# A change to a kernel

A Trainium2 kernel in raw Bass. Each change is traced through the code before it is run; then its result is given, and at the end why.

## The inputs

The reference program's inputs, by name, type and shape:

~~~text
x: float32 [16, 128, 128]
cond_1024: float32 [16, 128]
L0_cond_Wx: float32 [128, 512]
L0_cond_Wh: float32 [128, 512]
L0_cond_b: float32 [512]
L0_attn_W_theta: float32 [32, 128]
L0_attn_W_phi: float32 [32, 128]
L0_attn_W_g: float32 [128, 128]
L0_cond2_Wx: float32 [128, 512]
L0_cond2_Wh: float32 [128, 512]
L0_cond2_b: float32 [512]
L0_ffn_W1: float32 [128, 512]
L0_ffn_b1: float32 [512]
L0_ffn_W2: float32 [512, 128]
L0_ffn_b2: float32 [128]
~~~

## The kernel

This version passes the check below. Parts that the changes do not touch are left out, as marked.

~~~python
import math
from contextlib import ExitStack
import concourse.bass as bass
from concourse import mybir
def build(nc, x, cond, l1_wx, l1_wh, l1_b, w_theta, w_phi, w_g,
          l2_wx, l2_wh, l2_b, f_w1, f_b1, f_w2, f_b2, out):
    f32 = mybir.dt.float32
    bf16 = mybir.dt.bfloat16
    f16 = mybir.dt.float16
    ALU = mybir.AluOpType
    ACT = mybir.ActivationFunctionType
    NB, T, D = x.shape
    H = D
    LAT = w_theta.shape[0]
    P = 128
    CH = P // NB
    NCH = T // CH
    ITER = NCH // 2
    STEPS = 2 * CH
    NJ = f_w1.shape[1] // P
    FILL1 = [0, 4, 1, 2, 1, 4, 2, 4]
    FILL2 = [2, 2, 1, 2, 2, 2, 3, 3]
    GI, GF, GO, GG = range(4)
    SEEDED = [GG, GI, GO]
# ... lines 25 to 30 left out
    with ctx:
# ... lines 32 to 38 left out
        xT = sb("xT", [P, NCH + 1, P])
        x2T = sb("x2T", [P, NCH + 1, P])
# ... lines 41 to 43 left out
        ones = sb("ones", [P, P])
        wx = [sb(f"wx{n}", [P, 4 * H]) for n in (1, 2)]
        wh = [sb(f"wh{n}", [P, 4 * H]) for n in (1, 2)]
        bias = [sb(f"bias{n}", [P, 4 * H]) for n in (1, 2)]
# ... lines 48 to 67 left out
        w1 = sb("w1", [P, NJ * P])
        w2 = sb("w2", [P, NJ, D])
        b1 = sb("b1", [P, NJ])
# ... lines 71 to 74 left out
        h_hi = sb("h_hi", [P, STEPS, NB], f16)
        h_lo = sb("h_lo", [P, STEPS, NB], f16)
# ... lines 77 to 79 left out
        ring = sb("ring", [P, STEPS, NB])
        hist = sb("hist", [P, 2, P])
        hist_late = sb("hist_late", [P, NB, T - STEPS])
# ... lines 83 to 91 left out
        relu = sb("relu", [P, NJ, P])
        y_sb = sb("y_sb", [P, 2, D])
        fbank = [ps("fbank0"), ps("fbank1")]
        gbank, ibank, cell = ps("gbank"), ps("ibank"), ps("cell")
        bankU, bankV, bankY = ps("bankU"), ps("bankV"), ps("bankY")
        c_scan, tanhc = cell[:, 0:2 * NB], cell[:, 2 * NB:3 * NB]
# ... lines 98 to 102 left out
        def shared_cols(p, g):
            if g == GO:
                return bankV[:, (2 + p) * P:(3 + p) * P]
            return (gbank if g == GG else ibank)[:, p * P:(p + 1) * P]
        ident_ready = sem("ident_ready")
        weights2_loaded = sem("weights2_loaded")
# ... lines 109 to 124 left out
        rows_kept = sem("rows_kept")
# ... lines 126 to 137 left out
        o_done = [sem("o_done1"), sem("o_done2")]
        c_ready = [sem("c_ready1"), sem("c_ready2")]
        h_ready = [sem("h_ready1"), sem("h_ready2")]
        hi_ready = [sem("hi_ready1"), sem("hi_ready2")]
# ... lines 142 to 144 left out
        bias_spread = sem("bias_spread")
        seeds2_kept = sem("seeds2_kept")
        seeded = sem("seeded")
        rows_ready = sem("rows_ready")
# ... lines 149 to 161 left out
        x2_first = sem("x2_first")
# ... lines 163 to 165 left out
        x2_projected = sem("x2_projected")
        hidden_ready = sem("hidden_ready")
        relu_done = sem("relu_done")
# ... lines 169 to 171 left out
        y_stored = [sem("y_stored0"), sem("y_stored1")]
        block = ctx.enter_context(nc.Block())
        def gate_cols(g):
            return slice(g * H, (g + 1) * H)
        x_ctb = x.rearrange("b (c t) d -> c t b d", t=CH)
        out_tb = out.rearrange("b (c t) d -> c t b d", t=CH)
# ... lines 178 to 185 left out
        def part(layer, which, g):
            return wh_parts[layer][:, which, gate_cols(g)]
        def rest_of_first(g):
            nc.vector.scalar_tensor_tensor(out=part(0, 1, g), in0=wh[0][:, gate_cols(g)], scalar=w_unit(0),
# ... lines 190 to 197 left out
        def _(sp):
# ... lines 199 to 201 left out
            sp.dma_start(bias[0][0:1, :], l1_b.unsqueeze(0)).then_inc(bias1_loaded, 16)
# ... lines 203 to 205 left out
            def move_rows(c, slot):
                sp.wait_ge(rows_kept, c + 3 + (c == NCH - 1))
                sp.dma_start(rows_t[c * CH:(c + 1) * CH, :, :], rows[:, slot, :]).then_inc(rows_moved[slot], 16)
            for c in range(NCH):
                if c < NCH - 1:
                    sp.wait_ge(x_transposed, c + 1)
                    sp.dma_start(x_rows[:, c % 2, :], x_ctb[min(c + 2, NCH - 1)]).then_inc(rows_loaded[c % 2], 16)
                if c >= 1:
                    move_rows(c - 1, c % 2)
            move_rows(NCH - 1, 0)
            sp.sem_inc(y_stored[0], 16)
            sp.sem_inc(y_stored[1], 32)
# ... lines 218 to 221 left out
            def bring(i, half):
                c = i * 2 + half
                sp.wait_ge(y_ready, c)
                sp.dma_start(xres[:, half:half + 1, :], x2T[:, bass.ds(c, 1), :]).then_inc(xres_loaded[half], 16)
                sp.wait_ge(x2_projected, c)
                sp.dma_start(xin[:, 1 - half:2 - half, :], x2T[:, bass.ds(c + 1, 1), :]
                             ).then_inc(xin_loaded[1 - half], 16)
            def store(c, slot, count):
                sp.wait_ge(y_copied, count + 1)
                sp.dma_start(out_tb[c], y_sb[:, slot, :]).then_inc(y_stored[slot], 16)
            sp.dma_start(xres[:, 1, :], x2T[:, 1, :]).then_inc(xres_loaded[1], 16)
            store(0, 0, 2)
            with sp.Fori(1, ITER) as i:
# ... lines 235 to 237 left out
                sp.dma_start(out_tb[bass.ds(c1, 1)].rearrange("o t b d -> (o t) b d"), y_sb[:, 1, :]
                             ).then_inc(y_stored[1], 16)
# ... lines 240 to 242 left out
                sp.dma_start(out_tb[bass.ds(c2, 1)].rearrange("o t b d -> (o t) b d"), y_sb[:, 0, :]
                             ).then_inc(y_stored[0], 16)
            store(NCH - 1, 1, NCH + 1)
            for slot in range(2):
                sp.wait_ge(y_stored[slot], 16 * (NCH // 2 + 1 + slot))
        @block.gpsimd
        def _(pool):
            nc.gpsimd.memset(ident[:], 0.0).then_inc(ident_ready, 1)
            pool.wait_ge(ident_ready, 1)
            nc.gpsimd.affine_select(out=ident[:], in_=ident[:], compare_op=ALU.not_equal, fill=1.0, base=0,
                                    pattern=[[-1, P]], channel_multiplier=1).then_inc(ident_ready, 1)
            nc.gpsimd.memset(wtp[:], 0.0).then_inc(wtp_cleared, 1)
            pool.wait_ge(wtp_cleared, 1)
            pool.dma_start(wtp[0:LAT, 0, :], w_theta).then_inc(attn_w_loaded, 16)
            pool.dma_start(wtp[0:LAT, 1, :], w_phi).then_inc(attn_w_loaded, 16)
            pool.dma_start(wg_rows[:], w_g).then_inc(attn_w_loaded, 16)
            nc.gpsimd.memset(bias[1][:], 0.0).then_inc(bias2_cleared, 1)
            pool.wait_ge(bias2_cleared, 1)
            pool.dma_start(bias[1][0:1, :], l2_b.unsqueeze(0)).then_inc(weights2_loaded, 16)
            pool.dma_start(wx[1][:], l2_wx).then_inc(weights2_loaded, 16)
            pool.dma_start(wh[1][:], l2_wh).then_inc(wh2_loaded, 16)
            pool.dma_start(w1[:], f_w1).then_inc(weights2_loaded, 16)
            pool.dma_start(w2[:], f_w2.rearrange("(j p) d -> p j d", p=P)).then_inc(weights2_loaded, 16)
            pool.dma_start(b1[:], f_b1.rearrange("(j p) -> p j", p=P),
                           allow_slow_non_contiguous=True).then_inc(weights2_loaded, 16)
            pool.dma_start(b2[:], f_b2.unsqueeze(0).broadcast_to([P, D])).then_inc(weights2_loaded, 16)
            nc.gpsimd.memset(x2T[:, NCH, :], 0.0).then_inc(set2_ready, 1)
            nc.gpsimd.memset(rows[:, 0, :], 0.0).then_inc(rows_cleared, 1)
        UP_BANKS = [bankU, cell, gbank, fbank[0]]
        @block.tensor
        def _(pe):
            def gate_out(p, g):
                return fbank[p][:, 0:P] if g == GF else shared_cols(p, g)
            def step_out(p, t, g):
                return gate_out(p, g)[:, NB * t:NB * t + NB]
            def bias_gate(layer, p, g, start=False):
                return nc.tensor.matmul(gate_out(p, g), bias[layer][:, gate_cols(g)], ones[:],
                                        start=start or g == GF, stop=False, skip_group_check=True)
            def project_gate(layer, p, g, tile):
                return nc.tensor.matmul(gate_out(p, g), wx[layer][:, gate_cols(g)], tile,
                                        start=False, stop=False, skip_group_check=True)
            warm_four = warm_w[:].unsqueeze(1).broadcast_to([P, 4, P])
            warm_three = warm_w[:].unsqueeze(1).broadcast_to([P, 3, P])
            def keep_warm(n):
                for k in range(n):
                    nc.tensor.matmul(fbank[k % 2][:, :], warm_w[:], warm_four, start=True, stop=True)
            def fill(p, n):
                for _ in range(n):
                    nc.tensor.matmul(fbank[1 - p][:, P:4 * P], warm_w[:], warm_three, start=False, stop=True,
                                     skip_group_check=True)
            def initial(layer, g):
                return nc.tensor.matmul(step_out(0, 0, g), wh[layer][:, gate_cols(g)], h0[:], start=False,
                                        stop=True, skip_group_check=True)
# ... lines 296 to 302 stand in the diff
                        pe.wait_ge(seeded, after_seeds[g])
                    for part in parts:
                        last = nc.tensor.matmul(step_out(p, t, g), wh_parts[layer][:, part, gate_cols(g)],
                                                h[:, (s - 1) % STEPS, :],
                                                start=False, stop=True, skip_group_check=True)
                    return last
                pe.wait_ge(h_ready[layer], count)
                nc.tensor.matmul(step_out(p, t, GF), whf[layer][:], ring[:, (s - 1) % STEPS, :],
                                 start=False, stop=True, skip_group_check=True).then_inc(f_ready[layer], 1)
                pe.wait_ge(hi_ready[layer], count)
                passes(h_hi, GG, (0, 1))
                passes(h_hi, GI, (0,))
                pe.wait_ge(lo_ready[layer], count)
                passes(h_lo, GG, (0, 1)).then_inc(g_ready[layer], 1)
                passes(h_hi, GI, (1,))
# ... lines 318 to 323 stand in the diff
            pe.wait_ge(consts_ready, 1)
            keep_warm(7)
            fill(0, 1)
            pe.wait_ge(ident_ready, 2)
            pe.wait_ge(rows_loaded[0], 16)
            nc.tensor.transpose(bankU[:, 0:P], x_rows[:, 0, :], ident[:]).then_inc(x_transposed, 1)
            fill(0, 1)
            pe.wait_ge(cond_loaded, 16)
            nc.tensor.transpose(bankY[:, 0:NB], cond_rows[:], ident[0:NB, 0:NB]).then_inc(cond_transposed, 1)
            pe.wait_ge(consts_ready, 2)
            pe.wait_ge(bias1_loaded, 16)
            bias_gate(0, 0, GG, start=True)
            pe.wait_ge(wh1_loaded, 16)
            pe.wait_ge(h0_kept, 1)
            bias_gate(0, 0, GI, start=True)
            initial(0, GI)
            top_product(0, fbank[1][:, 0:P])
            initial(0, GG)
            pe.wait_ge(xT_kept, 1)
            pe.wait_ge(wx1_loaded, 16)
            project_gate(0, 0, GG, xT[:, 0, :]).then_inc(g_ready[0], 1)
            project_gate(0, 0, GI, xT[:, 0, :]).then_inc(i_ready[0], 1)
            nc.tensor.matmul(bankV[:, :], zeros[:, 0:P], warm_four, start=True, stop=True, skip_group_check=True)
            bias_gate(0, 0, GO)
            initial(0, GO)
            project_gate(0, 0, GO, xT[:, 0, :]).then_inc(o_ready[0], 1)
            bias_gate(0, 0, GF)
            project_gate(0, 0, GF, xT[:, 0, :]).then_inc(f_ready[0], 1)
# ... lines 352 to 359 left out
            def row_products(half, bank):
                nc.tensor.matmul(bank[:, 0:2 * D], ring[:, CH * half:CH * half + CH, :].rearrange("p t b -> p (t b)"),
                                 proj[:].rearrange("p a n -> p (a n)"), start=True, stop=True).then_inc(rows_ready, 1)
# ... lines 363 to 368 left out
            def rhs(i, p):
                return xT[:, bass.ds(i * 2 + (p + 1), 1), :].rearrange("p c n -> p (c n)")
            def beside1(i, s, first=False, last=False):
                p, t = s // CH, s % CH
                if t == 0:
                    pe.wait_ge(rows_loaded[1 - p], i * 16 + 16 * (p + 1))
                    nc.tensor.transpose(bankU[:, 0:P], x_rows[:, 1 - p, :], ident[:]).then_inc(x_transposed, 1)
                if s == 2 and first:
                    pe.wait_ge(rows_kept, 1)
                    pe.sem_inc(rows_ready, 1)
                if t == 0 and not (first and s == 0):
                    pe.wait_ge(rows_kept, i * 2 + (p + 1))
                    row_products(1 - p, bankY)
                if t == 0:
# ... lines 383 to 392 stand in the diff
                                     ).then_inc(queries_ready, 1)
                if t == 4:
                    pe.wait_ge(queries_kept, i * 2 + (p + 1))
                    pe.wait_ge(rows_kept, i * 2 + (p + 2))
                    score_products(0, ring[:, CH * (1 - p):CH * (2 - p), :].rearrange("p t b -> p (t b)"), 0, 2 * P
# ... lines 398 to 416 stand in the diff
                    early_attention(rows[:, p, D:2 * D], 0, 0, 2 * P)
            def seeds_before(c, t):
                return {1: {GG: c * 3 + 1, GI: c * 3 + 2}, 2: {GO: c * 3 + 3}}.get(t, {})
            for s in range(STEPS):
                if s == 1:
# ... lines 422 to 444 stand in the diff
            last_keys = ring[:, CH:STEPS, :].rearrange("p t b -> p (t b)")
            pe.wait_ge(h_ready[0], T)
            score_products(0, last_keys, 0, P).then_inc(scores_ready, 1)
            nc.tensor.matmul(bankU[:, D:2 * D], last_keys, proj[:, 1, :], start=True, stop=True
# ... lines 449 to 456 stand in the diff
            fill(1, 1)
            pe.wait_ge(x2_first, 1)
            project_gate(1, 0, GG, x2T[:, 0, :]).then_inc(g_ready[1], 1)
            project_gate(1, 0, GI, x2T[:, 0, :]).then_inc(i_ready[1], 1)
            project_gate(1, 0, GO, x2T[:, 0, :]).then_inc(o_ready[1], 1)
            project_gate(1, 0, GF, x2T[:, 0, :]).then_inc(f_ready[1], 1)
            pe.sem_inc(x2_projected, 1)
            pe.wait_ge(parts_ready[1], PARTS[1])
            def outer_pair(q):
                if q >= 1:
                    pe.wait_ge(p_kept, q)
                for k in range(2):
                    last = nc.tensor.matmul(bankU[:, P * k:P * k + P],
                                            rows_t[:, 2 * q + k, 0:D], rows_t[:, 2 * q + k, D:2 * D],
                                            start=True, stop=True)
                last.then_inc(outer_ready, 1)
            LATE = T - STEPS
            def attend_pair(q):
                pe.wait_ge(p_kept, q + 1)
                if q >= 1:
                    pe.wait_ge(x2_done, q)
                for k in range(2):
                    last = nc.tensor.matmul(bankY[:, LATE * k:LATE * k + LATE],
                                            p_batch[:, 2 * q + k, :],
                                            hist_late[:, 2 * q + k, :], start=True, stop=True)
                last.then_inc(late_attn_ready, 1)
            def ffn_up(half, j, bank=bankU):
                return nc.tensor.matmul(bank[:, P * j:P * j + P],
                                        w1[:, j * P:j * P + P],
                                        ring[:, CH * half:CH * half + CH, :].rearrange("p t b -> p (t b)"),
                                        start=True, stop=True)
            def ffn_down(j):
                return nc.tensor.matmul(bankY[:, 0:D], relu[:, j, :], w2[:, j, :], start=False, stop=(j == NJ - 1))
# ... lines 490 to 500 stand in the diff
                    score_products(0, last_keys, P, P)
                    score_products(P, hist[:, 0, :], P, P).then_inc(scores_ready, 1)
                if s == 1:
                    pe.wait_ge(rows0_kept, 1)
                    pe.wait_ge(scores_kept, NCH + 2)
                    fill(0, 2)
                    pe.wait_ge(o_done[1], 2)
                    early_attention(rows[:, 0, D:2 * D], 0, P, P)
                    early_attention(rows0[:], P, P, P).then_inc(early_attn_ready, 1)
                if s == 2:
                    pe.wait_ge(rows_moved[1], 16 * (ITER + 1))
# ... lines 512 to 547 stand in the diff
                    pe.wait_ge(relu_done, 4 + 2)
                    ffn_down(0)
                    ffn_down(1)
                if s == 15:
                    pe.wait_ge(relu_done, 4 + 4)
                    ffn_down(2)
                    ffn_down(3).then_inc(y_ready, 2)
            with pe.Fori(1, ITER) as i:
                for s in range(STEPS):
                    p, t = s // CH, s % CH
                    c = i * 2 + p
                    step(1, s, i * STEPS + s,
                         after_seeds={SEEDED[t - 1]: c * 3 + (3 * NCH + t)} if t in (1, 2, 3) else {})
                    if t == 0:
                        pe.wait_ge(y_copied, c + 1)
                        for j in range(2):
                            ffn_up(1 - p, j)
                    if t == 1:
                        for j in range(2, 4):
                            last = ffn_up(1 - p, j)
                        last.then_inc(hidden_ready, 1)
                    if t == 2:
                        pe.wait_ge(xres_loaded[1 - p], i * 16 + 16)
                        pe.wait_ge(y_copied, c + 1)
                        residual(xres[:, 1 - p, :])
                    if t == 4:
                        pe.wait_ge(relu_done, c * 4 + 2)
# ... lines 575 to 601 stand in the diff
                else:
                    pe.wait_ge(relu_act_done, 1 + j // 2)
                last = ffn_down(j)
            last.then_inc(y_ready, 1)
        @block.scalar
        def _(act):
            act.dma_start(wh[0][:], l1_wh).then_inc(wh1_loaded, 16)
            act.dma_start(wx[0][:], l1_wx).then_inc(wx1_loaded, 16)
            act.wait_ge(ident_ready, 2)
            nc.scalar.activation(warm[:], ident[:, 0:1], ACT.Sigmoid)
            act.wait_ge(x_transposed, 1)
            nc.scalar.mul(xT[:, 0, :], bankU[:, 0:P], Z_UNIT).then_inc(xT_kept, 1)
            act.wait_ge(cond_transposed, 1)
            nc.scalar.mul(h0[:], bankY[:, 0:NB], Z_UNIT).then_inc(h0_kept, 1)
            def high_parts(layer):
                nc.scalar.mul(wh_parts[layer][:, 0, :], wh[layer][:], w_unit(layer)).then_inc(parts_ready[layer], 1)
            def keep_proj(k):
# ... lines 619 to 623 left out
                else:
                    nc.scalar.mul(proj_at[:], bankY[:, 2 * P:3 * P], pair_back(0)).then_inc(rows_kept, 1)
            def set_layer2(s):
                if s == 4:
                    act.wait_ge(weights2_loaded, 96)
# ... lines 629 to 636 left out
                if s == 14:
                    nc.scalar.mul(whf[1][:], wh[1][:, gate_cols(GF)], w_unit(1)).then_inc(parts_ready[1], 1)
                if s == 15:
                    nc.scalar.mul(w1[:], w1[:], h_back(1)).then_inc(set2_ready, 1)
            def step(layer, s, n, first=False, opening=False):
                p, t = s // CH, s % CH
                n1 = n + 1
                if opening:
                    act.sem_inc(f_done[layer], 1)
                else:
                    act.wait_ge(f_ready[layer], n1)
                    nc.scalar.activation(fgate[:], fbank[p][:, NB * t:NB * t + NB],
                                         ACT.Sigmoid, scale=1.0 / Z_UNIT).then_inc(f_done[layer], 1)
                if first:
                    act.wait_ge(scale_made[0], SCALED - 2)
                    high_parts(0)
                act.wait_ge(g_ready[layer], n1)
                nc.scalar.activation(g_slots, shared_cols(p, GG)[:, NB * t:NB * t + NB],
                                     ACT.Tanh, scale=1.0 / Z_UNIT).then_inc(scan_inputs[layer], 1)
                act.wait_ge(i_ready[layer], n1)
                nc.scalar.activation(i_slots, shared_cols(p, GI)[:, NB * t:NB * t + NB],
                                     ACT.Sigmoid, scale=1.0 / Z_UNIT).then_inc(scan_inputs[layer], 1)
                act.wait_ge(o_ready[layer], n1)
                nc.scalar.activation(ogate[:], shared_cols(p, GO)[:, NB * t:NB * t + NB],
                                     ACT.Sigmoid, scale=1.0 / Z_UNIT).then_inc(o_done[layer], 1)
                act.wait_ge(c_ready[layer], n1)
                nc.scalar.activation(tanhc, c_psum, ACT.Tanh).then_inc(h_inputs[layer], 1)
            def keep_rows(slot, i, c, bank=bankY):
                act.wait_ge(rows_moved[slot], i * 16 + 16)
                act.wait_ge(rows_ready, c + 1)
                nc.scalar.copy(rows[:, slot, :], bank[:, 0:2 * D]).then_inc(rows_kept, 1)
            def keep_seeds(k):
                act.wait_ge(bias_spread, k + 1)
                nc.scalar.copy(seeds[0][:, k, :], shared_cols(1, SEEDED[k])).then_inc(seeded, 1)
            def seed(layer, p, kinds):
                for k in kinds:
# ... lines 673 to 682 stand in the diff
                if t < 2 and not (first and s < 2):
                    seed(int(last), p, ((0, 1), (2,))[t])
                if t == 1:
                    c = at(act, i * 2 + (p + 1))
                    act.wait_ge(x_transposed, i * 2 + (p + 2))
                    nc.scalar.mul(xT[:, bass.ds(c, 1), :].rearrange("p c n -> p (c n)"),
                                  bankU[:, 0:P], Z_UNIT).then_inc(xT_kept, 1)
                if t == 2 and s == 2 and first:
                    act.wait_ge(rows_cleared, 1)
                    nc.scalar.copy(same_batch[:].rearrange("p (c n) -> p c n", c=2),
                                   bankY[:, 3 * P:4 * P].unsqueeze(1).broadcast_to([P, 2, P])).then_inc(rows_kept, 1)
                elif t == 2:
                    keep_rows(p, i, i * 2 + p)
# ... lines 696 to 701 stand in the diff
                if s < 2:
                    keep_proj(s)
                set_layer2(s)
            with act.Fori(1, ITER - 1) as i:
                for s in range(STEPS):
                    step(0, s, i * STEPS + s)
                    beside1(i, s)
# ... lines 709 to 716 stand in the diff
            for s in range(STEPS):
                step(1, s, s, opening=s == 0)
# ... lines 719 to 725 stand in the diff
                    nc.scalar.copy(p_batch[:, 2 * q:2 * q + 2, :].rearrange("p a n -> p (a n)"),
                                   bankU[:, 0:2 * D]).then_inc(p_kept, 1)
            with act.Fori(1, ITER) as i:
                for s in range(STEPS):
                    step(1, s, i * STEPS + s)
                    if s % CH < 3:
                        seed(1, s // CH, (s % CH,))
            for j in (1, 3):
                act.wait_ge(hidden_ready, NCH + 1 + j)
                nc.scalar.activation(relu[:, j, :], UP_BANKS[j][:, P * j:P * j + P], ACT.Relu,
                                     bias=b1[:, j:j + 1]).then_inc(relu_act_done, 1)
        @block.vector
        def _(dve):
            nc.vector.memset(warm_w[:], 1.0).then_inc(consts_ready, 1)
            nc.vector.memset(bias[0][:], 0.0).then_inc(bias1_cleared, 1)
            nc.vector.memset(ones[:], Z_UNIT)
            nc.vector.memset(zeros[:], 0.0).then_inc(consts_ready, 1)
            nc.vector.memset(ring[:, CH:STEPS, :], 0.0).then_inc(ring_cleared, 1)
# ... lines 744 to 748 left out
            nc.vector.tensor_copy(batch_of[:].rearrange("p (t b) -> p t b", b=NB),
                                  ident[0:NB, 0:NB].unsqueeze(1).broadcast_to([NB, CH, NB])).then_inc(batch_ready, 1)
# ... lines 751 to 780 left out
            def fills_of(layer, made):
                dve.wait_ge(scale_made[layer], made)
                nc.vector.tensor_scalar(unit_fill[layer][:], ones[:, 0:NB], h_unit(layer), 1.0 / Z_UNIT,
# ... lines 784 to 789 left out
            top_of(0, fbank[1][:, 0:P])
# ... lines 791 to 794 left out
            nc.vector.tensor_scalar(whf[0][:], wh[0][:, gate_cols(GF)], w_unit(0), None,
                                    ALU.mult).then_inc(parts_ready[0], 1)
            dve.wait_ge(parts_ready[0], 2)
            rest_of_first(GG)
            def step(layer, s, n, first=False, opening=False):
                n1 = n + 1
                if not opening:
                    dve.wait_ge(f_done[layer], n1)
                    nc.vector.tensor_tensor(out=fc_slots, in0=fgate[:], in1=c_psum,
                                            op=ALU.mult).then_inc(scan_inputs[layer], 1)
                dve.wait_ge(scan_inputs[layer], n * 3 + 3)
                nc.vector.tensor_tensor_scan(out=c_scan, data0=scan_mul, data1=scan_add, initial=0.0,
                                             op0=ALU.mult, op1=ALU.add).then_inc(c_ready[layer], 1)
                if first:
                    rest_of_first(GI)
                dve.wait_ge(o_done[layer], n1)
                nc.vector.tensor_tensor(out=ogate_h[:], in0=ogate[:], in1=unit_fill[layer][:],
                                        op=ALU.mult).then_inc(h_inputs[layer], 1)
                dve.wait_ge(h_inputs[layer], n * 2 + 2)
                nc.vector.tensor_tensor(out=ring[:, s, :], in0=tanhc, in1=ogate_h[:],
                                        op=ALU.mult).then_inc(h_ready[layer], 1)
                nc.vector.tensor_tensor(out=h_hi[:, s, :], in0=tanhc, in1=ogate_h[:],
                                        op=ALU.mult).then_inc(hi_ready[layer], 1)
                dve.wait_ge(hi_ready[layer], n1)
                nc.vector.tensor_tensor(out=h_lo[:, s, :], in0=ring[:, s, :], in1=h_hi[:, s, :],
                                        op=ALU.subtract).then_inc(lo_ready[layer], 1)
                if first:
                    rest_of_first(GO)
# ... lines 823 to 825 left out
            def early_x2(c):
                dve.wait_ge(early_attn_ready, c + 1)
                nc.vector.scalar_tensor_tensor(out=x2T[:, c, :], in0=xT[:, c, :], scalar=1.0 / Z_UNIT,
                                               in1=bankV[:, P * c:P * c + P], op0=ALU.mult, op1=ALU.add
                                               ).then_inc(x2_first, 1)
            def beside1(i, s):
                p, t = s // CH, s % CH
# ... lines 833 to 835 left out
                if t == CH - 1:
                    kept = ring[:, CH * p:CH * p + CH, :]
                    if isinstance(i, int):
                        out = hist[:, p, :].rearrange("p (t b) -> p t b", b=NB)
                    else:
                        out = hist_late[:, :, bass.ds(i * STEPS + (p * CH - STEPS), CH)].rearrange("p b t -> p t b")
# ... lines 842 to 846 left out
            for s in range(STEPS):
                step(0, s, s, first=s == 0, opening=s == 0)
# ... lines 849 to 858 left out
                if s == 4:
                    top_of(1, bankU[:, 2 * P:3 * P])
# ... lines 861 to 872 left out
            with dve.Fori(1, ITER) as i:
                for s in range(STEPS):
                    step(0, s, i * STEPS + s)
                    beside1(i, s)
            dve.wait_ge(scores_ready, NCH + 1)
            keep_scores(P)
            dve.wait_ge(lo_ready[0], T)
# ... lines 880 to 882 left out
            def late_x2(q):
                dve.wait_ge(late_attn_ready, q + 1)
                nc.vector.scalar_tensor_tensor(out=late(x2T)[:, 2 * q:2 * q + 2],
                                               in0=late(xT)[:, 2 * q:2 * q + 2], scalar=1.0 / Z_UNIT,
                                               in1=bankY[:, 0:2 * (T - STEPS)].rearrange(
                                                   "p (b c t) -> p b c t", b=2, t=CH),
                                               op0=ALU.mult, op1=ALU.add).then_inc(x2_done, 1)
            def late(tile):
                return tile[:, 2:NCH, :].rearrange("p c (t b) -> p b c t", b=NB)
            dve.sem_inc(y_copied, 2)
            dve.sem_inc(relu_done, 4)
            def relu_block(j, bank=bankU):
                nc.vector.tensor_scalar(relu[:, j, :], bank[:, P * j:P * j + P],
                                        b1[:, j:j + 1], 0.0, ALU.add, ALU.max).then_inc(relu_done, 1)
            for s in range(STEPS):
                step(1, s, s, opening=s == 0)
                if s == 0:
                    dve.wait_ge(scores_ready, NCH + 2)
                    keep_scores(2 * P)
                if s == 1:
# ... lines 903 to 913 stand in the diff
                    dve.wait_ge(y_stored[0], 16)
                    dve.wait_ge(y_ready, 2)
                    nc.vector.tensor_tensor(out=y_sb[:, 0, :], in0=bankY[:, 0:D], in1=b2[:],
                                            op=ALU.add).then_inc(y_copied, 1)
            with dve.Fori(1, ITER) as i:
                for s in range(STEPS):
                    p, t = s // CH, s % CH
                    step(1, s, i * STEPS + s)
# ... lines 922 to 941 stand in the diff
        'L0_cond2_Wx', 'L0_cond2_Wh', 'L0_cond2_b', 'L0_ffn_W1', 'L0_ffn_b1', 'L0_ffn_W2', 'L0_ffn_b2']
def kernel(**inputs):
    import numpy as _np
    import concourse.bacc as _bacc
    from concourse import mybir as _mybir
    from concourse.bass_utils import run_bass_kernel_spmd as _run
    nc = _bacc.Bacc("TRN2", target_bir_lowering=False, num_devices=1)
    arrays, args = {}, []
    for name in _INS:
        a = _np.ascontiguousarray(inputs[name])
        arrays[f"in_{name}_dram"] = a
        args.append(nc.dram_tensor(f"in_{name}_dram", a.shape, _mybir.dt.from_np(a.dtype), kind="ExternalInput").ap())
    x = inputs['x']
# ... lines 955 to 958 left out
~~~

## The check

Each version is built for the chip and then run in the instruction-level simulator with its race detector on. The run must end, and the outputs must be finite and agree with the reference within bounds. A version can fail by a data race, a semaphore race, a deadlock, NaN or inf, wrong values, a read of memory that it has not written, or a refusal by the build. The simulator fills memory that was never written with NaN and refuses most reads of bytes that still belong to an earlier tile.

## Change 1, to the kernel above

~~~diff
--- before.py
+++ after.py
@@ -296,7 +296,7 @@
             def top_product(layer, out, made=2):
                 pe.wait_ge(scale_made[layer], made)
                 nc.tensor.matmul(out, ones[:], w_diag[:], start=True, stop=True).then_inc(top_ready[layer], 1)
-            def step(layer, s, count, o_parts=None, after_seeds={}):
+            def step(layer, s, count, o_parts=None, after_seeds={}, x2_read=None):
                 p, t = s // CH, s % CH
                 def passes(h, g, parts):
                     if h is h_hi and 0 in parts and g in after_seeds:
@@ -318,6 +318,8 @@
                 passes(h_lo, GI, (0, 1)).then_inc(i_ready[layer], 1)
                 if o_parts:
                     pe.wait_ge(parts_ready[layer], o_parts)
+                if x2_read:
+                    pe.wait_ge(x2_first, x2_read)
                 passes(h_hi, GO, (0, 1))
                 passes(h_lo, GO, (0, 1)).then_inc(o_ready[layer], 1)
             first_two = hist[:, 0:2, :].rearrange("p c n -> p (c n)")
@@ -383,10 +385,6 @@
                     if first and s == 0:
                         pe.wait_ge(scale_made[0], 3)
                     bias_gate(int(last), 1 - p, GF)
-                if s == 1 and first:
-                    pe.wait_ge(o_done[0], 2)
-                    for g in SEEDED:
-                        bias_gate(0, 1, g).then_inc(bias_spread, 1)
                 if t == 2:
                     pe.wait_ge(xT_kept, i * 2 + (p + 2))
                     nc.tensor.matmul(bankU[:, 0:2 * P], proj_at[:], first_two, start=True, stop=True
@@ -398,19 +396,31 @@
                                    ).then_inc(scores_ready, 1)
                 if t == 2 and not last:
                     project_gate(0, 1 - p, GF, rhs(i, p))
-                if s == 5 and first:
+                if first and s == 5:
                     pe.wait_ge(scale_made[1], 5)
-                fill(p, FILL1[t])
+                    pe.wait_ge(weights2_loaded, 96)
+                    for k, g in enumerate(SEEDED):
+                        nc.tensor.matmul(bankU[:, k * P:(k + 1) * P], bias[1][:, gate_cols(g)], ones[:],
+                                         start=True, stop=True).then_inc(bias_spread, 1)
+                else:
+                    fill(p, FILL1[t])
                 if last:
-                    fill(p, {2: 1, 3: 3, 4: 1}.get(t, 0))
-                if t in (3, 4):
-                    for g in (SEEDED[0:2], SEEDED[2:3])[t - 3]:
-                        pe.wait_ge(seeded, i * 6 + (3 * p + 3))
-                        pe.wait_ge(o_done[0], i * STEPS + (s + 1))
-                        if last:
-                            initial(1, g)
-                        else:
-                            project_gate(0, 1 - p, g, rhs(i, p))
+                    fill(p, {2: 1, 3: 1, 4: 1}.get(t, 0))
+                    due = {3: (GG,), 5: (GI,), 7: (GO,)}
+                elif first and p == 0:
+                    due = {3: (GG,), 4: (GI,), 5: (GO,)}
+                else:
+                    due = {3: (GG, GI), 4: (GO,)}
+                for g in due.get(t, ()):
+                    pe.wait_ge(seeded, t - 2 if first and p == 0 else i * 6 + (3 * p + 3))
+                    pe.wait_ge(o_done[0], i * STEPS + (s + 1))
+                    if last:
+                        initial(1, g)
+                    else:
+                        project_gate(0, 1 - p, g, rhs(i, p))
+                if first and s < 3:
+                    pe.wait_ge(o_done[0], s + 1)
+                    bias_gate(0, 1, SEEDED[s]).then_inc(bias_spread, 1)
                 if t == 6:
                     pe.wait_ge(scores_kept, i * 2 + (p + 1))
                     pe.wait_ge(o_done[0], i * STEPS + (s + 1))
@@ -422,23 +432,19 @@
                     pe.wait_ge(parts_ready[0], 4)
                 if s > 0:
                     step(0, s, s, o_parts=PARTS[0] if s == 1 else None,
-                         after_seeds=seeds_before(1, s - CH) if s > CH else {GG: 3} if s == 2 else {})
+                         after_seeds=seeds_before(1, s - CH) if s > CH else
+                         {SEEDED[s - 3]: s - 2} if 3 <= s <= 5 else {})
                 if s == 8:
                     pe.wait_ge(seeds2_kept, 1)
                 beside1(0, s, first=True)
                 if s == 4:
                     top_product(1, bankU[:, 2 * P:3 * P], 4)
-                if s == 7:
-                    pe.wait_ge(weights2_loaded, 96)
-                    for k, g in enumerate(SEEDED):
-                        nc.tensor.matmul(bankU[:, k * P:(k + 1) * P], bias[1][:, gate_cols(g)], ones[:],
-                                         start=True, stop=True).then_inc(bias_spread, 1)
             with pe.Fori(1, ITER - 1) as i:
                 for s in range(STEPS):
                     step(0, s, i * STEPS + s, after_seeds=seeds_before(i * 2 + s // CH, s % CH))
                     beside1(i, s)
             for s in range(STEPS):
-                if s == CH:
+                if s == CH - 1:
                     pe.wait_ge(set2_ready, SET2)
                 step(0, s, (ITER - 1) * STEPS + s, after_seeds=seeds_before(NCH - 2 + s // CH, s % CH))
                 beside1(ITER - 1, s, last=s >= CH)
@@ -449,8 +455,8 @@
                              ).then_inc(rows_ready, 1)
             nc.tensor.matmul(fbank[1][:, 0:D], last_keys, proj[:, 0, :], start=True, stop=True).then_inc(rows_ready, 1)
             fill(1, 1)
+            pe.wait_ge(rows_kept, NCH + 2)
             pe.wait_ge(scores_kept, NCH + 1)
-            pe.wait_ge(rows_kept, NCH + 2)
             early_attention(rows[:, 0, D:2 * D], 0, 0, P).then_inc(early_attn_ready, 1)
             pe.wait_ge(rows_kept, NCH + 3)
             bias_gate(1, 1, GF)
@@ -490,11 +496,10 @@
             def residual(x2):
                 return nc.tensor.matmul(bankY[:, 0:D], x2, ident[:], start=True, stop=False)
             for s in range(STEPS):
-                if s == 2:
-                    pe.wait_ge(x2_first, 2)
                 if s > 0:
-                    step(1, s, s, after_seeds={4: {GG: 3 * NCH + 1}, 5: {GI: 3 * NCH + 2}, 6: {GO: 3 * NCH + 3},
-                                               12: {GG: 3 * NCH + 4, GI: 3 * NCH + 5}, 13: {GO: 3 * NCH + 6}}.get(s, {}))
+                    step(1, s, s, x2_read=2 if s == 2 else None,
+                         after_seeds={2: {GG: 3 * NCH + 1, GI: 3 * NCH + 2}, 3: {GO: 3 * NCH + 3},
+                                      12: {GG: 3 * NCH + 4, GI: 3 * NCH + 5}, 13: {GO: 3 * NCH + 6}}.get(s, {}))
                 if s == 0:
                     nc.tensor.matmul(bankU[:, 0:D], hist[:, 0, :], proj[:, 1, :], start=True, stop=True
                                      ).then_inc(rows0_ready, 1)
@@ -512,36 +517,37 @@
                     pe.wait_ge(rows_moved[0], 16 * (ITER + 2))
                 if 2 <= s < 2 + NB // 2:
                     outer_pair(s - 2)
-                if s == 2:
+                if s == 3:
                     project_gate(1, 1, GF, x2T[:, 1, :])
                 if 4 <= s < 4 + NB // 2:
                     attend_pair(s - 4)
-                fill(s // CH, {2: 1, 3: 2, 12: 2, 13: 1, 14: 1, 15: 1}.get(s, 0))
-                if s in (4, 5, 6):
-                    pe.wait_ge(seeded, 3 * NCH + s - 3)
-                    pe.wait_ge(o_done[1], s + 1)
-                    last = project_gate(1, 1, SEEDED[s - 4], x2T[:, 1, :])
-                    if s == 6:
-                        last.then_inc(x2_projected, 1)
-                if s == 8:
-                    bias_gate(1, 0, GF)
-                if s in (10, 11):
+                if s in (10, 11, 12):
                     if s == 10:
                         pe.wait_ge(p_kept, NB // 2)
-                    for j in (2 * s - 20, 2 * s - 19):
+                    for j in ((0,), (1,), (2, 3))[s - 10]:
                         last = ffn_up(0, j)
-                    if s == 11:
+                    if s == 12:
                         last.then_inc(hidden_ready, 2)
+                if s == 13:
+                    bias_gate(1, 0, GF)
+                    project_gate(1, 0, GF, x2T[:, 2, :])
+                fill(s // CH, {2: 1, 12: 1, 13: 1, 14: 1, 15: 2}.get(s, 0))
+                if s in (2, 3):
+                    for g in ((GG,), (GI, GO))[s - 2]:
+                        pe.wait_ge(seeded, 3 * NCH + 2 * s - 3)
+                        pe.wait_ge(o_done[1], s + 1)
+                        last = project_gate(1, 1, g, x2T[:, 1, :])
+                    if s == 3:
+                        last.then_inc(x2_projected, 1)
                 if s == 12:
                     pe.wait_ge(x2_done, NB // 2)
-                    project_gate(1, 0, GF, x2T[:, 2, :])
-                    pe.wait_ge(seeded, 3 * NCH + 4)
+                    pe.wait_ge(seeded, 3 * NCH + 5)
                     pe.wait_ge(o_done[1], 13)
                     project_gate(1, 0, GG, x2T[:, 2, :])
+                    project_gate(1, 0, GI, x2T[:, 2, :])
                 if s == 13:
                     pe.wait_ge(seeded, 3 * NCH + 6)
                     pe.wait_ge(o_done[1], 14)
-                    project_gate(1, 0, GI, x2T[:, 2, :])
                     project_gate(1, 0, GO, x2T[:, 2, :]).then_inc(x2_projected, 1)
                 if s == 14:
                     residual(x2T[:, 0, :])
@@ -575,27 +581,30 @@
                         ffn_down(0)
                         ffn_down(1)
                     if t == 5:
+                        pe.wait_ge(relu_done, c * 4 + 3)
+                        ffn_down(2)
+                        fill(p, FILL2[t])
                         pe.wait_ge(relu_done, c * 4 + 4)
-                        ffn_down(2)
                         ffn_down(3).then_inc(y_ready, 1)
                     if t == 2:
                         pe.wait_ge(xin_loaded[1 - p], i * 16 + 16)
                     if t == 2:
                         bias_gate(1, 1 - p, GF)
                         project_gate(1, 1 - p, GF, xin[:, 1 - p, :])
-                    fill(p, FILL2[t])
+                    if t != 5:
+                        fill(p, FILL2[t])
                     if t in (3, 6, 7):
                         pe.wait_ge(seeded, c * 3 + (3 * NCH + {3: 1, 6: 2, 7: 3}[t]))
                         pe.wait_ge(o_done[1], i * STEPS + (s + 1))
                         last = project_gate(1, 1 - p, {3: GG, 6: GI, 7: GO}[t], xin[:, 1 - p, :])
                         if t == 7:
                             last.then_inc(x2_projected, 1)
+            pe.wait_ge(h_ready[1], T)
+            for j in range(NJ):
+                ffn_up(1, j, UP_BANKS[j]).then_inc(hidden_ready, 1)
             pe.wait_ge(xres_loaded[1], 16 * (ITER + 1))
             pe.wait_ge(y_copied, NCH + 1)
             residual(xres[:, 1, :])
-            pe.wait_ge(hi_ready[1], T)
-            for j in range(NJ):
-                ffn_up(1, j, UP_BANKS[j]).then_inc(hidden_ready, 1)
             for j in range(NJ):
                 if j % 2 == 0:
                     pe.wait_ge(relu_done, 4 * NCH + 1 + j // 2)
@@ -673,10 +682,7 @@
                     nc.scalar.copy(shared_cols(1 - p, SEEDED[k]), seeds[layer][:, k, :]).then_inc(seeded, 1)
             def beside1(i, s, first=False, last=False):
                 p, t = s // CH, s % CH
-                if first and s == 1:
-                    for k in range(3):
-                        keep_seeds(k)
-                if first and s == 7:
+                if first and s == 6:
                     act.wait_ge(bias_spread, 6)
                     nc.scalar.copy(seeds[1][:].rearrange("p k n -> p (k n)"), bankU[:, 0:3 * P]
                                    ).then_inc(seeds2_kept, 1)
@@ -696,6 +702,8 @@
                 if t == 3:
                     act.wait_ge(queries_ready, i * 2 + (p + 1))
                     nc.scalar.copy(queries[:], bankU[:, 0:2 * P]).then_inc(queries_kept, 1)
+                if first and 2 <= s <= 4:
+                    keep_seeds(s - 2)
             for s in range(STEPS):
                 step(0, s, s, first=s == 0, opening=s == 0)
                 beside1(0, s, first=True)
@@ -709,8 +717,8 @@
             for s in range(STEPS):
                 step(0, s, (ITER - 1) * STEPS + s)
                 beside1(ITER - 1, s, last=s >= CH)
+            act.wait_ge(rows_ready, NCH + 1)
             act.wait_ge(rows_moved[0], ITER * 16 + 16)
-            act.wait_ge(rows_ready, NCH + 1)
             nc.scalar.copy(rows[:, 0, D:2 * D], bankU[:, D:2 * D]).then_inc(rows_kept, 1)
             act.wait_ge(rows_ready, NCH + 2)
             nc.scalar.copy(rows[:, 0, 0:D], fbank[1][:, 0:D]).then_inc(rows_kept, 1)
@@ -719,7 +727,7 @@
                 if s == 0:
                     act.wait_ge(rows0_ready, 1)
                     nc.scalar.copy(rows0[:], bankU[:, 0:D]).then_inc(rows0_kept, 1)
-                seed(1, s // CH, {3: (0,), 4: (1,), 5: (2,), 11: (0, 1), 12: (2,)}.get(s, ()))
+                seed(1, s // CH, {1: (0, 1), 2: (2,), 11: (0, 1), 12: (2,)}.get(s, ()))
                 if 2 <= s < 2 + NB // 2:
                     q = s - 2
                     act.wait_ge(outer_ready, q + 1)
@@ -903,11 +911,11 @@
                     early_x2(1)
                 if 4 <= s < 4 + NB // 2:
                     late_x2(s - 4)
-                if s == 12:
+                if s == 13:
                     dve.wait_ge(hidden_ready, 2)
                     relu_block(0)
                     relu_block(1)
-                if s == 13:
+                if s == 14:
                     relu_block(2)
                     relu_block(3)
                 if s == 15:
@@ -922,20 +930,17 @@
                     c = i * 2 + p
                     if t == 2:
                         dve.wait_ge(hidden_ready, c + 1)
-                        relu_block(0)
-                        relu_block(1)
-                    if t == 3:
-                        relu_block(2)
-                        relu_block(3)
+                    if 2 <= t < 2 + NJ:
+                        relu_block(t - 2)
                     if t == 6:
                         dve.wait_ge(y_stored[1 - p], i * 16 + 16)
                         dve.wait_ge(y_ready, c + 1)
                         nc.vector.tensor_tensor(out=y_sb[:, 1 - p, :], in0=bankY[:, 0:D], in1=b2[:],
                                                 op=ALU.add).then_inc(y_copied, 1)
+            dve.wait_ge(y_stored[1], 16 * ITER + 16)
             for j in (0, 2):
                 dve.wait_ge(hidden_ready, NCH + 1 + j)
                 relu_block(j, UP_BANKS[j])
-            dve.wait_ge(y_stored[1], 16 * ITER + 16)
             dve.wait_ge(y_ready, NCH + 1)
             nc.vector.tensor_tensor(out=y_sb[:, 1, :], in0=bankY[:, 0:D], in1=b2[:], op=ALU.add).then_inc(y_copied, 1)
 _INS = ['x', 'cond_1024', 'L0_cond_Wx', 'L0_cond_Wh', 'L0_cond_b', 'L0_attn_W_theta', 'L0_attn_W_phi', 'L0_attn_W_g',
~~~

### Trace

1. The hunks, in order.
- `step` gains `x2_read`: a wait on `x2_first` before the GO passes (bankV).
- First iteration: the layer-1 bias spread goes from s=1 to s=0,1,2 (gbank, ibank, bankV; `bias_spread`). The layer-2 spread goes from s=7 to s=5 (bankU). The seeded projections follow a new `due` table.
- `after_seeds` in the first iteration changes to s=3,4,5; the `set2_ready` wait moves to s=7 of the last iteration.
- Two PE waits swap.
- Static layer-2 iteration: seeds, projections, `ffn_up` and GF work are moved (gbank, ibank, bankV, bankU, fbank).
- Layer-2 loop: `ffn_down(2)` and `ffn_down(3)` get separate `relu_done` waits.
- Tail: `ffn_up` into `UP_BANKS` precedes the residual, and its wait is on `h_ready[1]` instead of `hi_ready[1]`.
- ACT: `keep_seeds` at s=2,3,4, the seeds2 copy at s=6, layer-2 seeds at s=1,2.
- DVE: relu blocks at s=13,14 and t=2..5; the tail `y_stored` wait moves up.

2. First-iteration seeds. PE at s=0 waits `o_done[0]` 1 and writes gbank columns P:2P; s=1 does ibank, s=2 bankV. ACT runs `keep_seeds(0)` at s=2 after its own step 2, so PE's step-2 gate writes are complete. Could PE write gbank during that copy? Its next gbank write is step 3 GG, which waits `seeded` 1 through `{SEEDED[s - 3]: s - 2}`. At s=3 ACT copies ibank; PE's `due` there is GG only, and step 4 GI waits `seeded` 2. At s=4 ACT copies bankV; step 5 GO waits 3. The projections wait `t - 2` = 1, 2, 3, so each seed is copied before its projection is added. xT tile 1 is covered by the `xT_kept` wait at s=2. The suspicion closes there. No cycle appears: ACT's copies need `bias_spread` 1, 2, 3, signalled at the ends of PE steps 0, 1, 2.

3. Layer-2 spread at s=5. It writes bankU columns 0:3P. The `queries_kept` wait at t=4 orders ACT's earlier bankU copy. DVE's `top_of(1, bankU...)` follows a top product that waited `scale_made` 4; PE waits for 5 here. The increment inside `top_of` is on a left-out line. `weights2_loaded` 96 is six DMAs of 16, so bias[1] is present. ACT at s=6 waits `bias_spread` 6 = 3+3. PE's next bankU write is at s=8, after `seeds2_kept`. Closed on the printed lines.

4. Last layer-1 half. `due` is GG at t=3, GI at t=5, GO at t=7. The seeded target is `(ITER-1)*6+6` = 3*NCH, all made by ACT at s=8,9. Each initial product also waits `o_done[0]` s+1, so ACT has left that bank. The earlier `set2_ready` wait depends on the first iteration's `set_layer2`, so it does not block.

5. Layer-2 seeds. ACT writes gbank and ibank at s=1, after PE's step-1 gates; PE step 2 waits 3*NCH+1 and +2. ACT writes bankV at s=2. Could DVE's `early_x2(1)` still be reading bankV? PE's step-2 GO waits `x2_first` 2, and ACT's seed follows `o_ready` of that step, so that read is over. PE's projection of GG at s=2 waits +1, GI and GO at s=3 wait +3. Tile x2T 1 is complete by `x2_first` 2.

6. `x2_projected` reaches 2 at s=3 now, before `late_x2` has run. Can SP load x2T tile 3 too early? `bring(1, 0)` first waits `y_ready` 2, raised by PE at s=15 after `x2_done` at s=12. The early count therefore releases nothing unfinished; the left-out SP lines 218 to 221 stay unseen.

7. FFN at s=10..12. `p_kept` 8 frees bankU (NB=16), `hidden_ready` reaches 2 at s=12, and DVE reads at s=13 and s=14. PE at s=14 wants `relu_done` 6, given by DVE at s=13; at s=15 it wants 8, given at s=14. For the loop's first trip, c=2: relu_done starts at 8; the blocks at t=2,3,4,5 make 9,10,11,12. PE wants 10 at t=4, then 11 and 12 at t=5. The block at t=5 needs only PE's step 5, already issued, so there is no cycle. The next bankU write waits `y_copied`, which DVE raises after all four reads. A middle trip and the last have the same offsets.

8. Late projections. At s=12, GG and GI wait 3*NCH+5, made by ACT at s=11; GO at s=13 waits +6, made at s=12. GF bias and projection run together at s=13 in fbank[0], while ACT reads fbank[1]. Fine.

9. Tail, DVE. `y_stored[1]` needs 16*ITER+16: an initial 32 plus ITER-1 loop stores. None needs the moved relus, so no hang.

10. Tail, PE. `pe.wait_ge(h_ready[1], T)` is followed by `ffn_up(1, j, UP_BANKS[j])`, with `UP_BANKS = [bankU, cell, gbank, fbank[0]]`. The ring operand is ready at `h_ready`, and gbank and fbank[0] have no later gate readers. What still uses `cell`? `tanhc` is `cell[:, 2 * NB:3 * NB]`, columns 32:48. The DVE step writes `ring` from `tanhc` and increments `h_ready`; its next instruction writes `h_hi` with `in0=tanhc` and increments `hi_ready`. So `h_ready` = T does not cover the second read of the bank.

11. Does anything else order them? For j=1, PE writes `cell[:, P:2P]` with no further wait. The removed `pe.wait_ge(hi_ready[1], T)` was the wait in the tail that covered it. PE's last `hi_ready` wait inside a step is for T-1. The j=0 matmul to bankU delays the write, but a delay is no dependency. The bytes differ (columns 128:256 against 32:48), yet both lie in one bank and all quadrants. The Trainium skill's PSUM page says a TensorE write and a VectorE read of one bank and quadrant collide even at disjoint columns, and must be guarded by bank.

12. The residual placed afterwards waits `xres_loaded` and `y_copied` and uses bankY; it adds no second fault.

13. The seed, projection and relu reshuffles hold by their counts. The remaining fault is the unordered pair on bank `cell`: DVE's last `h_hi` read against PE's `ffn_up(1, 1, cell)`. In time the j=0 matmul may separate them, and values would stay right, so a checker that looked only at bytes or actual overlap could let it through. An ordering check by bank reports a data race. The forecast is that race.

Verdict before the run: it fails with a data race (chance of passing: 30 in 100).

### Result

The version failed with a data race.

~~~text
PsumBankConflict: PSUM bank conflict (core 0): PE WRITE(cell) and the earlier DVE READ(cell) both use PSUM bank 4, partitions 0-31, and nothing orders them: the earlier instruction is DVE instruction #1692 and engine PE is only synchronized with DVE instructions through #1691.
Prior Instruction I-4402 : DVE TensorTensor out=[dt.float16@h_hi_set+240:[[256, 128], [1, 16]]] in=[dt.float32@cell_set+32:[[512, 128], [1, 16]], dt.float32@ogate_h_set:[[16, 128], [1, 16]]] op=AluOpType.mult  update:S[hi_ready2]++1
Current Instruction I-2174 :  PE Matmult out=[dt.float32@cell_set+128:[[512, 128], [1, 128]]] in=[dt.float32@ring_set+128:[[256, 128], [1, 128]], dt.float32@w1_set+128:[[512, 128], [1, 128]]] start_tensor_calc=True stop_tensor_calc=True tile_size=(128, 128) tile_position=(0, 0)  update:S[hidden_ready]++1
~~~

## Trying a fix

Steps 10 and 11 found it: DVE #1692 is the last `h_hi` multiply, which raises `hi_ready2`; PE, synchronized through #1691, is I-2174, the `j=1` matmul into `cell`. Waiting for `hi_ready[1]` at `T` only there keeps the early `j=0` start.

~~~diff
--- before.py
+++ after.py
@@ -602,4 +602,6 @@
             pe.wait_ge(h_ready[1], T)
             for j in range(NJ):
+                if j == 1:
+                    pe.wait_ge(hi_ready[1], T)
                 ffn_up(1, j, UP_BANKS[j]).then_inc(hidden_ready, 1)
             pe.wait_ge(xres_loaded[1], 16 * (ITER + 1))
~~~

The new wait puts DVE's last read of `cell` before PE's first write there. The increment depends on nothing later in PE's queue, so no cycle forms. The `j=0` matmul uses `bankU`, whose relu reads PE already awaited through `relu_done`; `gbank` and `fbank[0]` follow the new wait. `hidden_ready` still ends at `NCH + 4`. A fault hidden after the reported matmul remains possible, but the printed tail counts agree, so a pass is expected. Chance of passing: 91 in 100.

The patched version passed the check.

The pass confirms that ordering the last `tanhc` read before the `j=1` write removes the reported fault; the patched version was not run on a chip. The patch cures the fault and keeps the early `j=0` product. It gives up part of the overlap: the `gbank` and `fbank[0]` products queue behind the new wait, though they touch no part of `cell`. The relocated seeds, projections and relu blocks passed together, none tested alone.

## Why change 1 failed

The deciding rule, from the Trainium skill's PSUM page, is that accesses by two engines to one bank and quadrant need ordering, even at disjoint columns. Before the change, the tail's `hi_ready[1]` wait for `T` gave that order to all four products; the operand `ring` alone needs only `h_ready`.

On a chip the skill page makes an actual overlap an error, mostly with wrong read data. Whether the bankU product ahead of it always hides the short read is not run. The damaged value would be the last `h_hi`, and through the subtraction that follows it the last `h_lo`; no printed instruction after that reads either, but the error status would remain.

The trace in hindsight. Steps 10 and 11 decided it, and they hold. Step 3 rested on the left-out increment in `top_of`; step 6 left SP lines unseen. The patched version keeps those moves, and the check raised no fault in them. The doubt in step 13, whether disjoint columns would escape the checker, is settled: the message goes by bank and partitions 0-31, not by column.

To carry over. When a wait is replaced by an earlier semaphore of the same engine, list every later instruction of that engine that still touches the PSUM banks accessed after the wait, by bank and quadrant and not by column.
